# A change to a kernel

A Trainium2 kernel in raw Bass. Each change is traced through the code before it is run; then its result is given, and at the end why.

## The inputs

From the reference program:

~~~python
kernel_name = 'mk_cond_seq_d2_seqx_r2_79ede9'
~~~

The reference program's inputs, by name, type and shape:

~~~text
x: float32 [64, 128, 512]
cond_2048: float32 [64, 1024]
mask_BxSx1_fk1: float32 [64, 128, 1]
mask_BxS_ff1: float32 [64, 128]
L0_cond_ln_w: float32 [512]
L0_cond_ln_b: float32 [512]
L0_cond_Wq: float32 [512, 512]
L0_cond_bq: float32 [512]
L0_cond_Wk: float32 [512, 512]
L0_cond_bk: float32 [512]
L0_cond_Wv: float32 [512, 512]
L0_cond_bv: float32 [512]
L0_cond_W_emb: float32 [1024, 1024]
L0_cond_b_emb: float32 [1024]
L0_cond_ln2_w: float32 [512]
L0_cond_ln2_b: float32 [512]
L0_cond_W_out: float32 [512, 512]
L0_cond_b_out: float32 [512]
L1_cond_norm_w: float32 [512]
L1_cond_norm_b: float32 [512]
L1_cond_q_w: float32 [512, 512]
L1_cond_q_b: float32 [512]
L1_cond_k_w: float32 [512, 512]
L1_cond_k_b: float32 [512]
L1_cond_v_w: float32 [512, 512]
L1_cond_v_b: float32 [512]
L1_cond_emb_w: float32 [1024, 1024]
L1_cond_emb_b: float32 [1024]
L1_cond_sb_norm_w: float32 [512]
L1_cond_sb_norm_b: float32 [512]
L1_cond_out_w: float32 [512, 512]
L1_cond_out_b: float32 [512]
~~~

## The kernel

This version passes the check below. Parts that the changes do not touch are left out, as marked.

~~~python
from contextlib import ExitStack
from itertools import islice, zip_longest
import concourse.bass as bass
from concourse import mybir
F32 = mybir.dt.float32
F32R = mybir.dt.float32r
ALU = mybir.AluOpType
ACT = mybir.ActivationFunctionType
AX_X = mybir.AxisListType.X
P = 128
PAIR = 2
# ... lines 12 to 21 stand in the diff
    return pair * per + k
def f32(ap):
    return ap.bitcast(F32)
def build(nc, T, out):
    x_d, cond_d = T["x"], T["cond_2048"]
    B, S, D = x_d.shape
    TE = cond_d.shape[1]
    NP = B // PAIR
    C = D // P
    H0, H1 = 8, 16
    HC = H1 // C
    D0, D1 = D // H0, D // H1
    KE = TE // P
    assert S == P and D1 == 32 and D0 == 64 and NP > 4
    x1_d = nc.dram_tensor("x_between_layers", [B, S, D], F32).ap()
    mask_d = nc.dram_tensor("mask_parts", [2, 2, B, S], F32).ap()
    root = ExitStack()
    with root:
        def sem(name):
            return root.enter_context(nc.semaphore(name))
        def sb(ctx, name, shape, dt=F32):
            return ctx.enter_context(nc.sbuf_tensor(name, shape, dt))
        ps = [root.enter_context(nc.psum_tensor(f"bank{i}", [P, 512], F32)) for i in range(8)]
        w_hi = sb(root, "w_hi", [P, 4, C, D], F32R)
        w_lo = sb(root, "w_lo", [P, 4, C, D], F32R)
        ident = sb(root, "ident", [P, P])
        ones = sb(root, "ones", [1, P])
        bias_all = sb(root, "bias_all", [P, 3, D])
        half_gain = sb(root, "half_gain", [P, 2, C, B])
# ... lines 51 to 56 stand in the diff
        eps = sb(root, "eps", [P, 2])
        neg_half = sb(root, "neg_half", [P, 2])
        vec_rows = {}
        at = 0
# ... lines 61 to 66 left out
        n_vec = at
        def vcol(name, c):
# ... lines 69 to 74 left out
        raw1_in = [sem(f"raw1_in{n}") for n in range(4)]
        bias1_ps, stored0 = sem("bias1_ps"), sem("l0_stored")
        with ExitStack() as both:
            raw1 = [sb(both, f"raw1_{n}", [P, C, D]) for n in range(4)]
# ... lines 79 to 86 stand in the diff
                       [vcol("L1_cond_norm_b", c) for c in range(C)], stored0, B, NP, D, C, H0, D0)
            second_weights(nc, mats[1], T, sem, sb, ps, w_hi, w_lo, raw1, raw1_in, ones, bias_all, qk_bias, vec,
# ... lines 89 to 95 stand in the diff
    for c in range(C):
        last = nc.scalar.activation(w_hi[:, n, c, :], raw[n][:, c, :], ACT.Copy, scale=gain(c))
    return last
def low_part_of(nc, w_hi, w_lo, raw, n, C, gain):
    if gain is None:
        return nc.vector.tensor_tensor(w_lo[:, n], raw[n][:], f32(w_hi[:, n]), ALU.subtract)
    for c in range(C):
        last = nc.vector.scalar_tensor_tensor(w_lo[:, n, c, :], raw[n][:, c, :], gain(c), f32(w_hi[:, n, c, :]),
# ... lines 104 to 110 stand in the diff
        mask_in = sb(ctx, "mask_in", [B, 2, P])
        mask_top = sb(ctx, "mask_top", [B, 2])
        mask_hi = sb(ctx, "mask_hi", [B, 2, P], F32R)
        mask_lo = sb(ctx, "mask_lo", [B, 2, P], F32R)
        cond = sb(ctx, "cond", [B, KE * P])
        cond_tanh = sb(ctx, "cond_tanh", [B, KE * P])
# ... lines 117 to 124 left out
        shift = sb(ctx, "shift", [P, 2, C, B])
        small_in, small_in2 = sem("small_in"), sem("small_in2")
        bias_loaded = sem("bias_loaded0")
        raw_in = [sem(f"raw_in0_{n}") for n in range(4)]
        emb_in = [sem(f"emb_in{q}") for q in range(EMB_PARTS)]
        zeroed, cleared = sem("zeroed"), sem("cleared0")
        ident_ready = sem("ident_ready")
# ... lines 132 to 137 stand in the diff
        bias_all_ps = sem("bias_all_ps0")
        emb_ps, emb_copied = sem("emb_ps"), sem("emb_copied")
        emb_T_ps, emb_step = sem("emb_T_ps"), sem("emb_step")
        EMB_BANKS, EMB_T_BANKS = (4, 5), (2, 1)
        BIAS_BANKS = (3, 6, 7)
        off = vec_rows["L0_cond_ln_b"][0]
# ... lines 144 to 192 left out
        def _(act):
            act.wait_ge(small_in, 16 * len(loads))
            nc.scalar.activation(cond_tanh[:], cond[:], ACT.Tanh, scale=0.5).then_inc(tanh_ready, 1)
            act.wait_ge(vec_ps, 1)
            nc.scalar.activation(vec[:, 0:2 * C], ps[0][:, 0:2 * C], ACT.Copy).then_inc(vec_ready, 1)
            act.wait_ge(mask_ps, 1)
            nc.scalar.activation(mask_col[:], ps[1][:, 0:2 * B].rearrange("p (l b) -> p l b", l=2), ACT.Copy)
# ... lines 200 to 205 stand in the diff
                high_part(nc, w_hi, raw, n, C, gain(n)).then_inc(split, 1)
            act.wait_ge(vec_ps, 2)
            nc.scalar.activation(vec[:, 2 * C:n_vec], ps[0][:, 2 * C:n_vec], ACT.Copy).then_inc(vec_ready, 1)
            for k in range(3):
                act.wait_ge(bias_all_ps, k + 1)
                nc.scalar.activation(bias_all[:, k, :], ps[BIAS_BANKS[k]][:, :], ACT.Copy)
        @block.vector
        def _(dve):
# ... lines 214 to 217 left out
            dve.wait_ge(mask_ps, 1)
            nc.vector.tensor_scalar(mask_in[:], mask_in[:], -1.0, 1.0, ALU.mult, ALU.add).then_inc(mask_step, 1)
            dve.wait_ge(mask_step, 1)
            nc.vector.tensor_scalar(mask_in[:], mask_in[:], BIG, None, ALU.mult).then_inc(mask_step, 1)
# ... lines 222 to 246 left out
            for n, pre in enumerate((("L0_cond_b_emb", "L0_cond_ln2_w", "L0_cond_ln2_b"),
# ... lines 248 to 254 left out
                for c in range(C):
                    at = (c % 2) * P + (c // 2) * B
# ... lines 257 to 269 left out
                nc.vector.tensor_scalar(half_shift[:, n], shift[:, n], 0.5, None, ALU.mult).then_inc(emb_step, 1)
        @block.tensor
        def _(pe):
            pe.wait_ge(ident_ready, 1)
            pe.wait_ge(small_in, 16 * len(loads))
            nc.tensor.transpose(ps[0][:, 0:2 * C], vec_in[:], ident[0:2 * C, 0:2 * C]).then_inc(vec_ps, 1)
            for n in range(2):
                last = nc.tensor.transpose(ps[1][:, n * B:(n + 1) * B], mask_in[:, n, :], ident[0:B, 0:B])
            last.then_inc(mask_ps, 1)
            pe.wait_ge(cond_step, 1)
            for k in range(KE):
# ... lines 281 to 286 stand in the diff
                for c in range(C):
                    last = nc.tensor.matmul(ps[BIAS_BANKS[n]][0:1, :], vec[:, off + c:off + c + 1], raw[n][:, c, :],
                                            start=(c == 0), stop=(c == C - 1))
                last.then_inc(bias_ps, 1)
            pe.wait_ge(small_in2, 16 * len(loads2))
            rest = n_vec - 2 * C
            nc.tensor.transpose(ps[0][:, 2 * C:n_vec], vec_in2[:], ident[0:rest, 0:rest]).then_inc(vec_ps, 1)
# ... lines 294 to 299 stand in the diff
                last.then_inc(emb_T_ps, 1)
            for q in range(0, EMB_PARTS, 2):
                for t in range(2):
                    pe.wait_ge(emb_in[q + t], 16)
                at = (q % 4) // 2 * DE
                for k in range(KE):
                    for t in range(2):
                        last = nc.tensor.matmul(ps[EMB_BANKS[q // 4]][B * t:B * t + B, at:at + DE], cond_T[:, k, :],
                                                w_emb[(q + t) % EMB_RING][:, k, :], start=(k == 0),
                                                stop=(k == KE - 1), tile_position=(0, B * t))
# ... lines 310 to 318 left out
def second_weights(nc, mats, T, sem, sb, ps, w_hi, w_lo, raw, raw_in, ones, bias_all, qk_bias, vec, vec_rows, vcol,
# ... lines 320 to 385 left out
def run(steps):
    last = None
    for last in steps:
        pass
    return last
# ... lines 391 to 393 left out
def woven(one, other, n=None):
    for _ in islice(zip_longest(one, other), n):
        pass
# ... lines 397 to 402 left out
def layer0(nc, ctx, sem, sb, ps, x_d, x1_d, xr, x_in, w_hi, w_lo, ident, bias_all, key_bias,
           half_gain, half_shift, mask_col, mask_d, eps, neg_half, next_w, next_raw, next_in, next_bias_ps,
           next_norm_b, stored, B, NP, D, C, H, DH):
    Q, K, V, O = range(4)
    BQ, BV, BO = range(3)
    HB = 2
    DV = DH + 1
    DY = P + HB
    A_BANKS = (6, 2)
    xn = sb(ctx, "xn", [P, PAIR, D])
# ... lines 413 to 437 left out
    rstd = sb(ctx, "rstd", [P, PAIR])
# ... lines 439 to 442 left out
    mask_rows = sb(ctx, "mask_rows", [P, RING, PAIR * P], F32R)
# ... lines 444 to 453 left out
        def load_masks(pair, slot):
            for n, r in enumerate((64, 96)):
                sp.dma_start(f32(mask_rows[r:r + 1, slot, :]),
                             mask_d[0, n, bass.ds(pair * PAIR, PAIR)].rearrange("b t -> (b t)").unsqueeze(0))\
                    .then_inc(s["masks_in"], 16)
        load_masks(0, 0)
        load_masks(1, 1)
        for w, dst, arrived in zip(next_w, next_raw, next_in):
# ... lines 462 to 489 left out
        def norm(pair):
            pool.wait_ge(s["var"], seq(1, pair, 1))
            inverse_root(1, mv, ve, rstd, s["var_eps"], s["rstd"], pair)
# ... lines 493 to 540 left out
        def norm(pair, slot):
            dve.wait_ge(s["rstd"], seq(1, pair, 1))
            for b in range(PAIR):
                nc.vector.tensor_scalar(xn[:, b], xr[:, slot, b], mv[:, b, 0:1], rstd[:, b:b + 1], ALU.subtract,
                                        ALU.mult).then_inc(s["xn"], 1)
        def x_low(pair, banks):
            for b in range(PAIR):
                dve.wait_ge(s["xT_hi"], seq(PAIR, pair, b + 1))
                nc.vector.tensor_tensor(xT_lo[:, :, b, :], banks[b][:, :].rearrange("p (c t) -> p c t", c=C),
                                        f32(xT_hi[:, :, b, :]), ALU.subtract).then_inc(s["xT_lo"], 1)
# ... lines 551 to 661 left out
    def _(act):
        def x_high(pair, banks):
            for b in range(PAIR):
                act.wait_ge(s["xT_ps"], seq(PAIR, pair, b + 1))
                nc.scalar.activation(xT_hi[:, :, b, :], banks[b][:, :].rearrange("p (c t) -> p c t", c=C),
                                     ACT.Copy).then_inc(s["xT_hi"], 1)
        def key_exps(i):
            for j in range(2):
                act.wait_ge(s["k_neg"], seq(2, i, j + 1))
                for c in (2 * j, 2 * j + 1):
                    for b in range(PAIR):
                        at = (c - 2 * j) * PAIR * P + b * P
                        last = nc.scalar.activation(k_exp[:, c, b, :], ps[j][:, at:at + P], ACT.Exp,
                                                    bias=k_neg[:, c, b:b + 1])
# ... lines 676 to 679 left out
        def gates(prev):
            act.wait_ge(s["gains"], seq(1, prev, 1))
            for b in range(PAIR):
                act.wait_ge(s["z_ps"], seq(PAIR, prev, b + 1))
                for c in range(C):
                    last = nc.scalar.activation(g[:, b, c, :], ps[6 + b][:, c * P:(c + 1) * P], ACT.Identity,
                                                scale=gains[:, 0, c, b:b + 1], bias=gains[:, 1, c, b:b + 1])
# ... lines 687 to 719 left out
    def _(pe):
        pe.wait_ge(s["preset"], 2)
        def x_transposed(pair):
            for b in range(PAIR):
                pe.wait_ge(s["xn"], seq(PAIR, pair, b + 1))
                for c in range(C):
                    last = nc.tensor.transpose(ps[2 + b][:, c * P:(c + 1) * P], xn[:, b, c * P:(c + 1) * P], ident[:])
                last.then_inc(s["xT_ps"], 1)
# ... lines 728 to 733 left out
        def out_rows(prev, b):
            pe.wait_ge(s["h_lo"], seq(PAIR, prev, b + 1))
            done = None
            for done in project_rows(nc, w_hi, w_lo, O, h_hi, h_lo, b, ps[b], C):
                yield
            done.then_inc(s["o_ps"], 1)
        def weights_turned(i, b):
            pe.wait_ge(s["q_exp"], seq(PAIR, i, b + 1))
            pe.wait_ge(s["v"], seq(PAIR, i, PAIR))
            for c in range(C):
                done = nc.tensor.transpose(ps[(6, 4)[b]][:, c * P:(c + 1) * P], q_exp[:, b, c * P:(c + 1) * P],
                                           ident[:])
            done.then_inc(s["q_tr"], 1)
            for c in range(C):
                done = nc.tensor.transpose(ps[(7, 5)[b]][:, c * P:(c + 1) * P], k_exp[:, c, b, :], ident[:])
            done.then_inc(s["k_tr"], 1)
        x_transposed(0)
        def body(i, first, more, last):
            pe.wait_ge(s["masks_in"], 64 if first else seq(32, i, 32))
            for f in range(C):
                dst = ps[f // 2][:, (f % 2) * PAIR * P:(f % 2 + 1) * PAIR * P]
# ... lines 755 to 758 left out
                done = run(project_features(nc, w_hi, w_lo, K, f, xT_hi, xT_lo, dst, C, False))
# ... lines 760 to 775 left out
            outputs1 = () if first else out_rows(i - 1, 1)
            run(islice(outputs1, 7))
            for b in range(PAIR):
# ... lines 779 to 782 left out
                for c in range(C):
                    for r in range(2):
                        rows = slice(DH * r, DH * r + DH)
                        done = nc.tensor.matmul(ps[A_BANKS[b]][rows, c * DV:(c + 1) * DV], k_rows[:, b, c, rows],
                                                v[:, b, 2 * c + r, :], start=True, stop=True,
                                                tile_position=(0, DH * r))
                done.then_inc(s["att_ps"], 1)
            run(outputs1)
            for b in range(PAIR):
                banks = ((4, 5), (6, 7))[b]
                pe.wait_ge(s["att"], seq(PAIR, i, b + 1))
                for c in range(C):
                    done = nc.tensor.matmul(ps[banks[c // 2]][:, (c % 2) * DY:(c % 2 + 1) * DY], qT[:, b, c, :],
                                            att[:, b, c, :], start=True, stop=True)
                done.then_inc(s["y_ps"], 1)
# ... lines 798 to 807 left out
        next_bias(0)
        z_transposed(NP - 1)
        next_bias(1)
# ... lines 811 to 817 stand in the diff
    HY = H // 2
# ... lines 819 to 832 stand in the diff
    g = sb(ctx, "g1", [P, PAIR, C, P])
    th = sb(ctx, "th1", [P, PAIR, C, P])
# ... lines 835 to 837 left out
    y_out = sb(ctx, "y_out", [P, PAIR, D])
# ... lines 839 to 844 left out
    rstd = sb(ctx, "rstd1", [P, PAIR])
    rstd_y = sb(ctx, "rstd_y1", [P, PAIR])
    gains = sb(ctx, "gains1", [P, 2, C, PAIR])
    mask_now = sb(ctx, "mask_now1", [P, PAIR])
    v_bias = sb(ctx, "v_bias1", [P, PAIR, D])
# ... lines 850 to 897 stand in the diff
                sp.wait_ge(s["stored"], seq(16 * PAIR, i - 1, 16 * PAIR))
# ... lines 899 to 904 stand in the diff
        sp.wait_ge(s["stored"], seq(16 * PAIR, NP - 1, 16 * PAIR))
    @block.gpsimd
    def _(pool):
        def end_rstd(prev, b):
            pool.wait_ge(s["y_var"], seq(PAIR, prev, b + 1))
            nc.gpsimd.tensor_tensor(ve_y[:, b:b + 1], mv_y[:, b, 1:2], eps[:, 0:1], ALU.add).then_inc(s["y_var_eps"], 1)
            pool.wait_ge(s["y_var_eps"], seq(PAIR, prev, b + 1))
            nc.gpsimd.tensor_tensor(rstd_y[:, b:b + 1], ve_y[:, b:b + 1], neg_half[:, 0:1],
                                    ALU.pow).then_inc(s["y_rstd"], 1)
        def end_gains(prev):
            nc.gpsimd.tensor_copy(gains[:, 0], half_gain[:, 1, :, bass.ds(prev * PAIR, PAIR)])
            nc.gpsimd.tensor_copy(gains[:, 1], half_shift[:, 1, :, bass.ds(prev * PAIR, PAIR)]).then_inc(s["gains"], 1)
        def norm(pair):
            pool.wait_ge(s["var"], seq(1, pair, 1))
            nc.gpsimd.tensor_tensor(ve[:], mv[:, :, 1], eps[:], ALU.add).then_inc(s["var_eps"], 1)
            pool.wait_ge(s["var_eps"], seq(1, pair, 1))
            nc.gpsimd.tensor_tensor(rstd[:], ve[:], neg_half[:], ALU.pow).then_inc(s["rstd"], 1)
        def biases(pair, slot, first):
            pool.wait_ge(s["xn"], seq(PAIR, pair, PAIR))
            if not first:
                pool.wait_ge(s["top"], seq(PAIR * C, pair - 1, PAIR * C))
# ... lines 926 to 930 left out
            nc.gpsimd.tensor_copy(mask_now[:], mask_col[:, 1, bass.ds(pair * PAIR, PAIR)]).then_inc(s["masks"], 1)
            pool.wait_ge(s["masks"], seq(1, pair, 1))
            for b in range(PAIR):
# ... lines 934 to 943 stand in the diff
                norm(i + 1)
            if not first:
# ... lines 946 to 951 stand in the diff
        end_rstd(NP - 1, 1)
    @block.vector
    def _(dve):
        def row_stats(pair, slot):
            dve.wait_ge(x_in, seq(16, pair, 16) if not isinstance(pair, int) or pair > 0 else 32)
            for b in range(PAIR):
                nc.vector.bn_stats(stats[:, b], xr[:, slot, b]).then_inc(s["stats"], 1)
# ... lines 959 to 963 left out
        def norm(pair, slot):
            dve.wait_ge(s["rstd"], seq(1, pair, 1))
            for b in range(PAIR):
                nc.vector.tensor_scalar(xn[:, b], xr[:, slot, b], mv[:, b, 0:1], rstd[:, b:b + 1], ALU.subtract,
                                        ALU.mult).then_inc(s["xn"], 1)
        def x_low(pair, b):
# ... lines 970 to 989 stand in the diff
            dve.wait_ge(s["y_ps"], seq(PAIR, prev, b + 1))
            nc.vector.reciprocal(p_sum[:, b, :].rearrange("p (c a) -> p c a", c=C),
                                 ps[banks[1]][:, 0:P].rearrange("p (a r) -> p r a", a=HC)[:, 0:C, :])\
                .then_inc(s["p_sum"], 1)
            dve.wait_ge(s["p_sum"], seq(PAIR, prev, b + 1))
# ... lines 995 to 999 left out
            nc.vector.bn_stats(stats_y[:, b], z[:, b]).then_inc(s["y_stats"], 1)
            dve.wait_ge(s["y_stats"], seq(PAIR, prev, b + 1))
            nc.vector.tensor_copy(seen[:], eps[:, 0:1])
            nc.vector.bn_aggr(mv_y[:, b], stats_y[:, b]).then_inc(s["y_var"], 1)
        def values(i, b, first):
# ... lines 1005 to 1008 left out
            nc.vector.scalar_tensor_tensor(v[:, b, :, 0:DH], ps[V_BANKS[b]][:, :].rearrange("p (h d) -> p h d", h=H),
                                           mask_now[:, b:b + 1], v_bias[:, b].rearrange("p (h d) -> p h d", h=H),
                                           ALU.mult, ALU.add).then_inc(s["v"], 1)
        def end_norm(prev, b):
            dve.wait_ge(s["y_rstd"], seq(PAIR, prev, b + 1))
            nc.vector.tensor_scalar(z[:, b], z[:, b], mv_y[:, b, 0:1], rstd_y[:, b:b + 1], ALU.subtract,
                                    ALU.mult).then_inc(s["z"], 1)
        def end_silu(prev, b):
            dve.wait_ge(s["tanh"], seq(PAIR, prev, b + 1))
            nc.vector.scalar_tensor_tensor(hs[:, b], th[:, b], 1.0, g[:, b], ALU.add, ALU.mult).then_inc(s["silu"], 1)
        def low_part(prev, b):
            dve.wait_ge(s["h_hi"], seq(PAIR, prev, b + 1))
            nc.vector.tensor_tensor(h_lo[:, :, b, :], hs[:, b], f32(h_hi[:, :, b, :]),
                                    ALU.subtract).then_inc(s["h_lo"], 1)
        def end_add(prev, slot, b):
            if isinstance(prev, int) and prev > 0:
                dve.wait_ge(s["stored"], seq(16 * PAIR, prev - 1, 16 * PAIR))
            dve.wait_ge(s["o_ps"], seq(PAIR, prev, b + 1))
# ... lines 1027 to 1032 stand in the diff
            last = nc.vector.memset(one_col[:, c, c:c + 1], 1.0)
        last.then_inc(s["preset"], 1)
        nc.vector.memset(p_sum[:], 1.0).then_inc(s["out"], PAIR)
        norm(0, 0)
# ... lines 1037 to 1076 stand in the diff
        for b in range(PAIR):
            end_outputs(NP - 1, b)
            end_norm(NP - 1, b)
        for b in range(PAIR):
            end_silu(NP - 1, b)
        for b in range(PAIR):
            low_part(NP - 1, b)
        for b in range(PAIR):
            end_add(NP - 1, (NP - 1) % RING, b)
    @block.scalar
    def _(act):
        def x_high(pair, b):
# ... lines 1089 to 1113 stand in the diff
                                 ACT.Copy).then_inc(s["yT"], 1)
            nc.scalar.activation(prob[:, b, C, :], ps[Y_BANKS[b][1]][:, 0:P], ACT.Copy).then_inc(s["yT"], 1)
        def gate(prev, b):
# ... lines 1117 to 1119 left out
            for c in range(C):
                last = nc.scalar.activation(g[:, b, c, :], ps[Z_BANKS[b]][:, c * P:(c + 1) * P], ACT.Identity,
                                            scale=gains[:, 0, c, b:b + 1], bias=gains[:, 1, c, b:b + 1])
# ... lines 1123 to 1125 left out
            nc.scalar.activation(th[:, b], g[:, b], ACT.Tanh).then_inc(s["tanh"], 1)
        def h_high(prev, b):
            act.wait_ge(s["silu"], seq(PAIR, prev, b + 1))
# ... lines 1129 to 1167 stand in the diff
        shift_out(NP - 1, 1)
        exps(NP - 1, 0)
        exps(NP - 1, 1)
# ... lines 1171 to 1173 left out
            gate(NP - 1, b)
            tanh(NP - 1, b)
        for b in range(PAIR):
# ... lines 1177 to 1193 stand in the diff
                last = nc.tensor.transpose(ps[Z_BANKS[b]][:, c * P:(c + 1) * P], z[:, b, c * P:(c + 1) * P], ident[:])
            last.then_inc(s["z_ps"], 1)
        def out_rows(prev, b):
            pe.wait_ge(s["h_lo"], seq(PAIR, prev, b + 1))
            done = None
            for done in project_rows(nc, w_hi, w_lo, O, h_hi, h_lo, b, ps[O_BANKS[b]], C):
                yield
            done.then_inc(s["o_ps"], 1)
        def projected(i, n, chunks):
            for f in chunks:
                dst = ps[QK_BANKS[n][f // 2]][:, (f % 2) * PAIR * P:(f % 2 + 1) * PAIR * P]
                done = None
                for done in project_features(nc, w_hi, w_lo, n, f, xT_hi, xT_lo, dst, C, True):
# ... lines 1207 to 1231 stand in the diff
                for a in range(HC):
                    last = nc.tensor.matmul(ps[Y_BANKS[b][0]][DH * a:DH * a + DH, c * P:(c + 1) * P],
                                            v[:, b, HC * c + a, :], prob[:, b, HC * c + a, :], start=True, stop=True,
                                            tile_position=(0, DH * a))
            last.then_inc(s["yT_ps"], 1)
            for c in range(C):
                for a in range(HC):
                    last = nc.tensor.matmul(ps[Y_BANKS[b][1]][DH * a:DH * a + DH, 0:P], one_col[:, c, :],
                                            prob[:, b, HC * c + a, :], start=(c == 0), stop=(c == C - 1),
                                            tile_position=(0, DH * a))
            last.then_inc(s["yT_ps"], 1)
        def turned(prev, b):
            for q in range(C + 1):
                if q == 0 or q == C:
                    pe.wait_ge(s["yT"], seq(2 * PAIR, prev, 2 * b + (1 if q == 0 else 2)))
                dst = ps[Y_BANKS[b][0]][:, q * P:(q + 1) * P] if q < C else ps[Y_BANKS[b][1]][:, 0:P]
                last = nc.tensor.transpose(dst, prob[:, b, q, :], ident[:])
# ... lines 1249 to 1273 stand in the diff
                if not first and f % 2 == 0:
                    pe.wait_ge(s["top"], seq(PAIR * C, i - 1, C + f // 2 + 1))
                keys = projected(i, 1, (f,))
                if not first and f == 1:
                    run(islice(keys, 4))
# ... lines 1279 to 1282 left out
            run(projected(i, 0, (0, 1)))
            if not first:
                mixed(i - 1, 0)
            run(projected(i, 0, (2,)))
# ... lines 1287 to 1313 stand in the diff
            weight_scores(NP - 1, b)
        for b in range(PAIR):
            mixed(NP - 1, b)
        for b in range(PAIR):
            run(turned(NP - 1, b))
# ... lines 1319 to 1343 left out
~~~

## The check

Each version is built for the chip and then run in the instruction-level simulator with its race detector on. The run must end, and the outputs must be finite and agree with the reference within bounds. A version can fail by a data race, a semaphore race, a deadlock, NaN or inf, wrong values, a read of memory that it has not written, or a refusal by the build. The simulator fills memory that was never written with NaN and refuses most reads of bytes that still belong to an earlier tile. The race detector takes semaphore waits and drains, with what follows from them, as order. Queue order serves between TensorE's matmuls and transposes, except in the row-tile case below; on another engine it does not order a compute instruction's write after an earlier compute instruction's read, whatever the distance. It also counts as data races, when nothing orders them, two engines on one PSUM bank and 32-partition quadrant, reads included; two matmuls from different row tiles of one tiling mode into one bank and quadrant; and two Pool instructions in which different Q7 cores both read or both write the same 16 partitions, the cores being counted from each operand's start partition. A wait on an engine's compute instruction covers its earlier compute instructions. Most reads of SBUF or PSUM bytes last written under another tensor's name are refused, padding included.

## Change 1, to the kernel above

~~~diff
--- before.py
+++ after.py
@@ -12,10 +12,6 @@
 RING = 3
 BIG = -1000000.0
 EPS = 1e-5
-ROW_MASK = 96
-ROW_SHIFT = 98
-K_SCORE = 98
-K_SHIFTED = 99
 def load_rows(sp, x, xr, pair, slot, arrived):
     sp.dma_start(xr[:, slot], x[bass.ds(pair * PAIR, PAIR)].rearrange("b t d -> t b d")).then_inc(arrived, 16)
 def seq(per, pair, k):
@@ -51,6 +47,7 @@
         half_shift = sb(root, "half_shift", [P, 2, C, B])
         vec = sb(root, "vec", [P, 64])
         mask_col = sb(root, "mask_col", [P, 2, B])
+        mask_off = sb(root, "mask_off", [P, B])
         qk_bias = sb(root, "qk_bias", [P, 2, C])
         xr = sb(root, "xr", [P, RING, PAIR, D])
         x_in = [sem("l0_x_in"), sem("l1_x_in")]
@@ -79,8 +76,8 @@
             with ExitStack() as ctx:
                 key_bias = sb(ctx, "key_bias", [P, D], F32R)
                 setup(nc, mats[0], T, sem, sb, ps, ident, ones, w_hi, w_lo, bias_all, key_bias, half_gain,
-                      half_shift, vec, vec_rows, n_vec, vcol, mask_col, mask_d, eps, neg_half, x_d, xr, x_in[0],
-                      raw1, B, D, C, KE)
+                      half_shift, vec, vec_rows, n_vec, vcol, mask_col, mask_off, mask_d, eps, neg_half, x_d, xr,
+                      x_in[0], raw1, B, D, C, KE)
                 layer0(nc, ctx, sem, sb, ps, x_d, x1_d, xr, x_in[0], w_hi, w_lo, ident, bias_all, key_bias,
                        half_gain, half_shift, mask_col, mask_d, eps, neg_half,
                        [T[w] for w, _ in mats[1]], raw1, raw1_in, bias1_ps,
@@ -89,7 +86,7 @@
                            vec_rows, vcol, x1_d, xr, x_in[1], bias1_ps, stored0, B, D, C)
         with ExitStack() as ctx:
             layer1(nc, ctx, sem, sb, ps, x1_d, out, xr, x_in[1], w_hi, w_lo, ident, bias_all, qk_bias,
-                   half_gain, half_shift, mask_col, mask_d, eps, neg_half, B, NP, D, C, HC, H1, D1)
+                   half_gain, half_shift, mask_col, mask_off, mask_d, eps, neg_half, B, NP, D, C, HC, H1, D1)
 def high_part(nc, w_hi, raw, n, C, gain):
     if gain is None:
         return nc.scalar.activation(w_hi[:, n], raw[n][:], ACT.Copy)
@@ -104,7 +101,8 @@
                                               ALU.mult, ALU.subtract)
     return last
 def setup(nc, mats, T, sem, sb, ps, ident, ones, w_hi, w_lo, bias_all, key_bias, half_gain, half_shift,
-          vec, vec_rows, n_vec, vcol, mask_col, mask_d, eps, neg_half, x_d, xr, x_in, emb_room, B, D, C, KE):
+          vec, vec_rows, n_vec, vcol, mask_col, mask_off, mask_d, eps, neg_half, x_d, xr, x_in, emb_room, B, D, C,
+          KE):
     with ExitStack() as ctx:
         vec_in = sb(ctx, "vec_in", [2 * C, P])
         vec_in2 = sb(ctx, "vec_in2", [n_vec - 2 * C, P])
@@ -132,6 +130,7 @@
         consts_ready = sem("consts_ready")
         vec_ps, vec_ready = sem("vec_ps"), sem("vec_ready")
         mask_ps, mask_step, mask_out = sem("mask_ps"), sem("mask_step"), sem("mask_out")
+        mask_off_ready = sem("mask_off_ready")
         tanh_ready, cond_step = sem("tanh_ready"), sem("cond_step")
         cond_ps, cond_ready = sem("cond_ps"), sem("cond_ready")
         bias_ps, bias_step, split = sem("bias_ps0"), sem("bias_step0"), sem("split0")
@@ -200,6 +199,8 @@
             act.wait_ge(cond_ps, 1)
             nc.scalar.activation(cond_T[:], ps[2][:, 0:KE * B].rearrange("p (k b) -> p k b", k=KE),
                                  ACT.Copy, scale=0.5).then_inc(cond_ready, 1)
+            act.wait_ge(mask_ps, 2)
+            nc.scalar.activation(mask_off[:], ps[1][:, 2 * B:3 * B], ACT.Copy).then_inc(mask_off_ready, 1)
             act.wait_ge(vec_ready, 1)
             for n in range(4):
                 act.wait_ge(raw_in[n], 16)
@@ -281,6 +282,8 @@
                 last = nc.tensor.transpose(ps[2][:, k * B:(k + 1) * B], cond_tanh[:, k * P:(k + 1) * P],
                                            ident[0:B, 0:B])
             last.then_inc(cond_ps, 1)
+            pe.wait_ge(mask_step, 4)
+            nc.tensor.transpose(ps[1][:, 2 * B:3 * B], mask_in[:, 1, :], ident[0:B, 0:B]).then_inc(mask_ps, 1)
             pe.wait_ge(vec_ready, 1)
             for n in range(3):
                 pe.wait_ge(raw_in[n], 16)
@@ -294,6 +297,8 @@
             pe.wait_ge(cond_ready, 1)
             def emb_turned(n):
                 pe.wait_ge(emb_copied, n + 1)
+                if n == 1:
+                    pe.wait_ge(mask_off_ready, 1)
                 for c in range(C):
                     last = nc.tensor.transpose(ps[EMB_T_BANKS[n]][:, c * P:(c + 1) * P],
                                                emb_rows[:, c * P:(c + 1) * P], ident[:])
@@ -811,7 +816,7 @@
         for b in range(PAIR):
             run(out_rows(NP - 1, b))
 def layer1(nc, ctx, sem, sb, ps, x1_d, out, xr, x_in, w_hi, w_lo, ident, bias_all, qk_bias,
-           half_gain, half_shift, mask_col, mask_d, eps, neg_half, B, NP, D, C, HC, H, DH):
+           half_gain, half_shift, mask_col, mask_off, mask_d, eps, neg_half, B, NP, D, C, HC, H, DH):
     Q, K, V, O = range(4)
     BV, BO = 1, 2
     HB = 512 // P
@@ -819,14 +824,15 @@
     xn = sb(ctx, "xn1", [P, PAIR, D])
     xT_hi = sb(ctx, "xT_hi1", [P, C, PAIR, P], F32R)
     xT_lo = sb(ctx, "xT_lo1", [P, C, PAIR, P], F32R)
-    parts = sb(ctx, "parts", [P, 4, C, PAIR, P], F32R)
-    Q_LO, Q_HI, K_HI, K_LO = range(4)
-    HI, LO = (Q_HI, K_HI), (Q_LO, K_LO)
-    stack = sb(ctx, "stack", [P, 2, HC, C, PAIR, P], F32R)
+    qk = sb(ctx, "qk", [P, 2, C, PAIR, P])
+    mask_rows = sb(ctx, "mask_rows1", [P, PAIR * P], F32R)
+    mask_add = sb(ctx, "mask_add", [P, PAIR])
+    one_rows = sb(ctx, "one_rows", [P, P], F32R)
+    chunk_of = sb(ctx, "chunk_of", [P, DH])
     v = sb(ctx, "v1", [P, PAIR, H, DH])
     one_col = sb(ctx, "one_col", [P, C, DH])
-    top = sb(ctx, "top", [P, PAIR, H])
-    top_T = sb(ctx, "top_T", [H, PAIR, P], F32R)
+    top = sb(ctx, "top", [P, PAIR, P])
+    top_T = sb(ctx, "top_T", [P, PAIR, C, P], F32R)
     prob = sb(ctx, "prob", [P, PAIR, H, P])
     p_sum = sb(ctx, "p_sum", [P, PAIR, H])
     z = sb(ctx, "z1", [P, PAIR, D])
@@ -850,48 +856,31 @@
     seen = sb(ctx, "seen1", [P, 1])
     s = {n: sem("l1_" + n) for n in (
         "preset", "rows_preset", "stats", "var", "var_eps", "rstd", "xn", "xT_ps", "xT_hi", "xT_lo", "masks", "v_bias", "x_biased",
-        "qk_ps", "qk_hi", "qk_lo", "stack", "v_ps", "v", "s_ps", "top", "top_ps", "top_T",
-        "shift0", "shift1", "w_ps", "prob", "yT_ps", "yT", "y_ps", "p_sum", "y", "y_stats", "y_var", "y_var_eps", "y_rstd", "z",
+        "qk_ps", "k", "q", "masks_in", "mask_add", "v_ps", "v", "s_ps", "top", "top_ps", "top_T", "w_ps", "prob", "yT_ps", "yT", "y_ps", "p_sum", "y", "y_stats", "y_var", "y_var_eps", "y_rstd", "z",
         "z_ps", "gains", "g", "tanh", "silu", "h_hi", "h_lo", "o_ps", "out", "stored")}
-    STACK_DMAS = HC * 6 + 1
     QK_BANKS = ((0, 1), (2, 3))
     W_BANKS = (4, 5, 6, 7)
     Y_BANKS = ((4, 5), (6, 7))
-    V_BANKS = (2, 3)
+    V_BANKS = (4, 6)
     S_BANKS = (0, 1, 2, 3)
     S_ORDER = ((0, 1, 2, 3), (2, 3, 0, 1))
-    Z_BANKS = (4, 5)
-    O_BANKS = (4, 5)
+    Z_BANKS = (5, 4)
+    O_BANKS = (5, 4)
     X_BANKS = (7, 6)
-    T_BANKS = (7, 6)
-    Z_AFTER = 11
+    T_BANKS = (7, 0)
     block = ctx.enter_context(nc.Block())
     @block.sync
     def _(sp):
-        sp.wait_ge(s["rows_preset"], 1)
-        def restack(i, first):
-            if not first:
-                sp.wait_ge(s["w_ps"], seq(PAIR * C, i - 1, PAIR * C))
-            sp.dma_start(f32(stack[ROW_MASK:ROW_MASK + 2, 1]).rearrange("r a c b t -> r (a c) (b t)"),
-                         mask_d[1, :, bass.ds(i * PAIR, PAIR)].rearrange("r b t -> r (b t)").unsqueeze(1)
-                         .broadcast_to([2, H, PAIR * P])).then_inc(s["stack"], 16)
-            def rows(side, part, r):
-                for a in range(HC):
-                    sp.dma_start(f32(stack[DH * r:DH * r + DH, side, a]),
-                                 f32(parts[DH * a:DH * a + DH, part])).then_inc(s["stack"], 16)
-            sp.wait_ge(s["qk_hi"], seq(2 * C, i, C))
-            rows(1, K_HI, 0)
-            rows(1, K_HI, 1)
-            sp.wait_ge(s["qk_lo"], seq(2 * C, i, C))
-            rows(1, K_LO, 2)
-            sp.wait_ge(s["qk_hi"], seq(2 * C, i, 2 * C))
-            rows(0, Q_HI, 0)
-            rows(0, Q_HI, 2)
+        def load_masks(pair):
+            for a in range(HC):
+                sp.dma_start(f32(mask_rows[DH * a:DH * a + 2, :]),
+                             mask_d[1, :, bass.ds(pair * PAIR, PAIR)].rearrange("r b t -> r (b t)"))\
+                    .then_inc(s["masks_in"], 16)
         def store(prev, b):
             sp.wait_ge(s["out"], seq(PAIR, prev + 1, b + 1))
             sp.dma_start(out[prev * PAIR + b], y_out[:, b]).then_inc(s["stored"], 16)
+        load_masks(0)
         def body(i, first, more, last):
-            restack(i, first)
             if not first:
                 store(i - 1, 0)
                 store(i - 1, 1)
@@ -899,6 +888,10 @@
             if more:
                 sp.wait_ge(x_in, seq(16, i, 32))
                 load_rows(sp, x1_d, xr, i + 2, (i + 2) % RING, x_in)
+            if not last:
+                sp.wait_ge(s["s_ps"], seq(PAIR * C, i, PAIR * C))
+                sp.wait_ge(s["masks_in"], seq(16 * HC, i, 16 * HC))
+                load_masks(i + 1)
         bodies(sp, NP, body)
         store(NP - 1, 0)
         store(NP - 1, 1)
@@ -934,10 +927,12 @@
                 last = nc.gpsimd.tensor_tensor(v_bias[:, b], bias_all[:, BV, :],
                                                mask_now[:, b:b + 1].broadcast_to([P, D]), ALU.mult)
             last.then_inc(s["v_bias"], 1)
+        def mask_column(pair, first):
+            if not first:
+                pool.wait_ge(s["prob"], seq(PAIR * C, pair - 1, PAIR * C))
+            nc.gpsimd.tensor_copy(mask_add[:], mask_off[:, bass.ds(pair * PAIR, PAIR)]).then_inc(s["mask_add"], 1)
+        nc.gpsimd.memset(f32(one_rows[:]), 1.0).then_inc(s["rows_preset"], 1)
         norm(0)
-        pool.wait_ge(s["rstd"], 1)
-        nc.gpsimd.memset(f32(stack[ROW_MASK:ROW_MASK + 3]), 1.0).then_inc(s["rows_preset"], 1)
-        pool.wait_ge(s["rows_preset"], 1)
         def body(i, first, more, last):
             biases(i, i % RING, first)
             if not last:
@@ -946,6 +941,7 @@
                 end_rstd(i - 1, 0)
                 end_gains(i - 1)
                 end_rstd(i - 1, 1)
+            mask_column(i, first)
         bodies(pool, NP, body)
         end_rstd(NP - 1, 0)
         end_gains(NP - 1)
@@ -970,20 +966,23 @@
             dve.wait_ge(s["xT_hi"], seq(PAIR, pair, b + 1))
             nc.vector.tensor_tensor(xT_lo[:, :, b, :], ps[X_BANKS[b]][:, :].rearrange("p (c t) -> p c t", c=C),
                                     f32(xT_hi[:, :, b, :]), ALU.subtract).then_inc(s["xT_lo"], 1)
-        def qk_low(i, n, chunks):
-            for c in chunks:
+        def keys_out(i, first):
+            if not first:
+                dve.wait_ge(s["w_ps"], seq(PAIR * C, i - 1, PAIR * C))
+            for c in range(C):
                 if c % 2 == 0:
-                    dve.wait_ge(s["qk_hi"], seq(2 * C, i, (1 - n) * C + c + 2))
+                    dve.wait_ge(s["qk_ps"], seq(C, i, c // 2 + 1))
                 at = (c % 2) * PAIR * P
-                nc.vector.scalar_tensor_tensor(
-                    parts[:, LO[n], c].rearrange("p b t -> p (b t)"), ps[QK_BANKS[n][c // 2]][:, at:at + PAIR * P],
-                    qk_bias[:, n, c:c + 1], f32(parts[:, HI[n], c]).rearrange("p b t -> p (b t)"), ALU.add,
-                    ALU.subtract).then_inc(s["qk_lo"], 1)
+                done = nc.vector.tensor_scalar(qk[:, K, c].rearrange("p b t -> p (b t)"),
+                                               ps[QK_BANKS[K][c // 2]][:, at:at + PAIR * P], qk_bias[:, K, c:c + 1],
+                                               None, ALU.add)
+                if c % 2:
+                    done.then_inc(s["k"], 1)
         def maxima(i, b, banks):
-            for j in banks:
-                dve.wait_ge(s["s_ps"], seq(PAIR * C, i, b * C + S_ORDER[b].index(j) + 1))
-                nc.vector.tensor_reduce(top[:, b, :].rearrange("p (a c) -> p a c", c=C)[:, :, j],
-                                        ps[S_BANKS[j]][:, :].rearrange("p (h t) -> p h t", h=HB), AX_X, ALU.max,
+            for a in banks:
+                dve.wait_ge(s["s_ps"], seq(PAIR * C, i, b * C + S_ORDER[b].index(a) + 1))
+                nc.vector.tensor_reduce(top[:, b, DH * a:DH * a + C],
+                                        ps[S_BANKS[a]][:, :].rearrange("p (c t) -> p c t", c=C), AX_X, ALU.max,
                                         negate=True).then_inc(s["top"], 1)
         def end_outputs(prev, b):
             banks = Y_BANKS[b]
@@ -1027,6 +1026,8 @@
             dve.wait_ge(s["x_biased"], seq(1, prev, 1))
             nc.vector.tensor_tensor(y_out[:, b], ps[O_BANKS[b]][:, :], xr[:, slot, b], ALU.add).then_inc(s["out"], 1)
         row_stats(0, 0)
+        nc.vector.memset(top[:], 0.0)
+        nc.vector.reduce_sum(chunk_of[:], ident[:].rearrange("p (a r) -> p r a", a=HC), AX_X)
         nc.vector.memset(one_col[:], 0.0).then_inc(s["preset"], 1)
         dve.wait_ge(s["preset"], 1)
         for c in range(C):
@@ -1037,40 +1038,35 @@
         x_low(0, 0)
         x_low(0, 1)
         def body(i, first, more, last):
-            qk_low(i, 1, range(C))
             if not last:
                 row_stats(i + 1, (i + 1) % RING)
-            qk_low(i, 0, (0, 1))
+                norm(i + 1, (i + 1) % RING)
+            keys_out(i, first)
             if not first:
                 end_outputs(i - 1, 0)
-            qk_low(i, 0, (2, 3))
-            if not last:
-                norm(i + 1, (i + 1) % RING)
-            if not first:
                 end_norm(i - 1, 0)
                 end_outputs(i - 1, 1)
             values(i, 0, first)
-            if not first:
+            maxima(i, 0, (0,))
+            if not first:
+                end_silu(i - 1, 0)
                 end_norm(i - 1, 1)
-                end_silu(i - 1, 0)
+            maxima(i, 0, (1,))
+            if not first:
                 low_part(i - 1, 0)
             values(i, 1, first)
-            maxima(i, 0, (0,))
+            maxima(i, 0, (2, 3))
             if not first:
                 end_silu(i - 1, 1)
-            maxima(i, 0, (1,))
+            if not last:
+                x_low(i + 1, 0)
             if not first:
                 low_part(i - 1, 1)
-            maxima(i, 0, (2,))
-            if not last:
-                x_low(i + 1, 0)
-            maxima(i, 0, (3,))
-            if not first:
                 end_add(i - 1, (i - 1) % RING, 0)
-            maxima(i, 1, (2,))
+            maxima(i, 1, (2, 3))
             if not last:
                 x_low(i + 1, 1)
-            maxima(i, 1, (3, 0, 1))
+            maxima(i, 1, (0, 1))
             if not first:
                 end_add(i - 1, (i - 1) % RING, 1)
         bodies(dve, NP, body)
@@ -1089,25 +1085,24 @@
             act.wait_ge(s["xT_ps"], seq(PAIR, pair, b + 1))
             nc.scalar.activation(xT_hi[:, :, b, :], ps[X_BANKS[b]][:, :].rearrange("p (c t) -> p c t", c=C),
                                  ACT.Copy).then_inc(s["xT_hi"], 1)
-        def qk_high(i, n, chunks):
+        def queries_out(i, chunks):
             for c in chunks:
                 if c % 2 == 0:
-                    act.wait_ge(s["qk_ps"], seq(C, i, (1 - n) * 2 + c // 2 + 1))
+                    act.wait_ge(s["qk_ps"], seq(C, i, 2 + c // 2 + 1))
                 at = (c % 2) * PAIR * P
-                nc.scalar.activation(parts[:, HI[n], c].rearrange("p b t -> p (b t)"),
-                                     ps[QK_BANKS[n][c // 2]][:, at:at + PAIR * P], ACT.Identity,
-                                     bias=qk_bias[:, n, c:c + 1]).then_inc(s["qk_hi"], 1)
-        def query_low_rows(i):
-            act.wait_ge(s["qk_lo"], seq(2 * C, i, 2 * C))
+                done = nc.scalar.activation(qk[:, Q, c].rearrange("p b t -> p (b t)"),
+                                            ps[QK_BANKS[Q][c // 2]][:, at:at + PAIR * P], ACT.Identity,
+                                            bias=qk_bias[:, Q, c:c + 1])
+                if c % 2:
+                    done.then_inc(s["q"], 1)
+        def exps(prev, b):
+            if b == 0:
+                act.wait_ge(s["mask_add"], seq(1, prev, 1))
             for a in range(HC):
-                act.dma_start(f32(stack[DH:2 * DH, 0, a]),
-                              f32(parts[DH * a:DH * a + DH, Q_LO])).then_inc(s["stack"], 16)
-        def exps(prev, b):
-            for j in range(C):
-                act.wait_ge(s["w_ps"], seq(PAIR * C, prev, b * C + j + 1))
-                nc.scalar.activation(prob[:, b, HB * j:HB * j + HB, :],
-                                     ps[W_BANKS[j]][:, :].rearrange("p (h t) -> p h t", h=HB),
-                                     ACT.Exp).then_inc(s["prob"], 1)
+                act.wait_ge(s["w_ps"], seq(PAIR * C, prev, b * C + a + 1))
+                nc.scalar.activation(prob[:, b].rearrange("p (c a) t -> p c a t", c=C)[:, :, a, :],
+                                     ps[W_BANKS[a]][:, :].rearrange("p (c t) -> p c t", c=C),
+                                     ACT.Exp, bias=mask_add[:, b:b + 1]).then_inc(s["prob"], 1)
         def copy_yT(prev, b):
             act.wait_ge(s["yT_ps"], seq(2 * PAIR, prev, 2 * b + 2))
             nc.scalar.activation(prob[:, b, 0:C, :].rearrange("p h t -> p (h t)"), ps[Y_BANKS[b][0]][:, :],
@@ -1129,39 +1124,34 @@
             nc.scalar.activation(h_hi[:, :, b, :], hs[:, b], ACT.Copy).then_inc(s["h_hi"], 1)
         def shift_out(i, b):
             act.wait_ge(s["top_ps"], seq(PAIR, i, b + 1))
-            nc.scalar.activation(top_T[:, b, :], ps[T_BANKS[b]][0:H, 0:P], ACT.Copy).then_inc(s["top_T"], 1)
-            act.wait_ge(s["top_T"], seq(PAIR, i, b + 1))
-            act.dma_start(f32(stack[ROW_SHIFT:ROW_SHIFT + 1, 0, :, :, b, :]).rearrange("o a c t -> o (a c) t"),
-                          f32(top_T[:, b, :])).then_inc(s[f"shift{b}"], 16)
+            for c in range(C):
+                done = nc.scalar.activation(top_T[:, b, c, :], ps[T_BANKS[b]][:, 0:P], ACT.Copy,
+                                            scale=chunk_of[:, c:c + 1])
+            done.then_inc(s["top_T"], 1)
+        act.wait_ge(s["preset"], 1)
         x_high(0, 0)
         x_high(0, 1)
         def body(i, first, more, last):
             if not first:
                 shift_out(i - 1, 1)
-            qk_high(i, 1, (0, 1))
-            if not first:
                 exps(i - 1, 0)
-            qk_high(i, 1, (2, 3))
-            if not first:
                 exps(i - 1, 1)
-            qk_high(i, 0, (0, 1))
+            queries_out(i, (0, 1))
             if not first:
                 copy_yT(i - 1, 0)
-            qk_high(i, 0, (2, 3))
+            queries_out(i, (2, 3))
             if not first:
                 copy_yT(i - 1, 1)
-            query_low_rows(i)
-            if not first:
                 gate(i - 1, 0)
                 tanh(i - 1, 0)
-            if not first:
                 h_high(i - 1, 0)
-            if not first:
                 gate(i - 1, 1)
                 tanh(i - 1, 1)
+            if not last:
+                x_high(i + 1, 0)
+            if not first:
                 h_high(i - 1, 1)
             if not last:
-                x_high(i + 1, 0)
                 x_high(i + 1, 1)
             shift_out(i, 0)
         bodies(act, NP, body)
@@ -1177,17 +1167,11 @@
             h_high(NP - 1, b)
     @block.tensor
     def _(pe):
-        def x_transposed(pair, first):
-            for b in range(PAIR):
-                pe.wait_ge(s["xn"], seq(PAIR, pair, b + 1))
-                if not first:
-                    pe.wait_ge(s["y"], seq(PAIR, pair - 2, PAIR))
-                for c in range(C):
-                    last = nc.tensor.transpose(ps[X_BANKS[b]][:, c * P:(c + 1) * P], xn[:, b, c * P:(c + 1) * P],
-                                               ident[:])
-                    if c == C - 1:
-                        last.then_inc(s["xT_ps"], 1)
-                    yield
+        def x_transposed(pair, b):
+            pe.wait_ge(s["xn"], seq(PAIR, pair, b + 1))
+            for c in range(C):
+                last = nc.tensor.transpose(ps[X_BANKS[b]][:, c * P:(c + 1) * P], xn[:, b, c * P:(c + 1) * P], ident[:])
+            last.then_inc(s["xT_ps"], 1)
         def z_transposed(prev, b):
             pe.wait_ge(s["z"], seq(PAIR, prev, b + 1))
             for c in range(C):
@@ -1207,25 +1191,34 @@
                     yield
                 if f % 2:
                     done.then_inc(s["qk_ps"], 1)
-        def value_rows(i, b):
-            pe.wait_ge(s["qk_lo"], seq(2 * C, i, 2 * (b + 1)))
+        def value_rows(i, b, first):
+            if not first:
+                pe.wait_ge(s["y"], seq(PAIR, i - 1, b + 1))
             done = None
             for done in project_rows(nc, w_hi, w_lo, V, xT_hi, xT_lo, b, ps[V_BANKS[b]], C):
                 yield
             done.then_inc(s["v_ps"], 1)
+        def heads(dst, weights, moving, b, order, signal):
+            for c in range(C):
+                for a in order:
+                    rows = slice(DH * a, DH * a + DH)
+                    last = nc.tensor.matmul(ps[dst[a]][:, c * P:(c + 1) * P], qk[rows, weights, c, b, :],
+                                            qk[rows, moving, c, b, :], start=False, stop=(c == C - 1),
+                                            tile_position=(DH * a, 0))
+                    if c == C - 1:
+                        last.then_inc(signal, 1)
         def weight_scores(prev, b):
-            pe.wait_ge(s[f"shift{b}"], seq(16, prev, 16))
-            for j in range(C):
-                if b == 0 and j < 2:
-                    pe.wait_ge(s["out"], seq(PAIR, prev, j + 1))
-                if b == 0 and j == 2:
-                    pe.wait_ge(s["top_T"], seq(PAIR, prev, PAIR))
-                if b == 1:
-                    pe.wait_ge(s["prob"], seq(PAIR * C, prev, j + 1))
-                for a in range(HC):
-                    last = nc.tensor.matmul(ps[W_BANKS[j]][:, a * P:(a + 1) * P], stack[0:K_SHIFTED, 1, a, j, b, :],
-                                            stack[0:K_SHIFTED, 0, a, j, b, :], start=True, stop=True)
-                last.then_inc(s["w_ps"], 1)
+            pe.wait_ge(s["top_T"], seq(PAIR, prev, b + 1))
+            if b == 0:
+                pe.wait_ge(s["out"], seq(PAIR, prev, PAIR))
+            else:
+                pe.wait_ge(s["prob"], seq(PAIR * C, prev, C))
+            for a in range(HC):
+                rows = slice(DH * a, DH * a + C)
+                nc.tensor.matmul(ps[W_BANKS[a]][:, :], one_rows[rows, :],
+                                 top_T[rows, b].rearrange("p c t -> p (c t)"), start=True, stop=False,
+                                 tile_position=(DH * a, 0))
+            heads(W_BANKS, K, Q, b, range(HC), s["w_ps"])
         def mixed(prev, b):
             pe.wait_ge(s["prob"], seq(PAIR * C, prev, C + 2 * (b + 1)))
             for c in range(C):
@@ -1249,25 +1242,25 @@
                 if q == C:
                     last.then_inc(s["y_ps"], 1)
                 yield
-        def scores(i, b, banks):
+        def scores(i, b, first):
             if b == 0:
-                pe.wait_ge(s["stack"], seq(16 * STACK_DMAS, i, 16 * STACK_DMAS))
-            for j in banks:
-                if b == 0 and j >= 2:
-                    pe.wait_ge(s["v"], seq(PAIR, i, j - 1))
-                if b == 1:
-                    pe.wait_ge(s["top"], seq(PAIR * C, i, j + 1))
-                for a in range(HC):
-                    last = nc.tensor.matmul(ps[S_BANKS[j]][:, a * P:(a + 1) * P], stack[0:K_SCORE, 0, a, j, b, :],
-                                            stack[0:K_SCORE, 1, a, j, b, :], start=True, stop=True)
-                    if a == HC - 1:
-                        last.then_inc(s["s_ps"], 1)
-                    if a % 2:
-                        yield
+                pe.wait_ge(s["masks_in"], seq(16 * HC, i, 16 * HC))
+                pe.wait_ge(s["q"], seq(2, i, 2))
+                pe.wait_ge(s["k"], seq(2, i, 2))
+            else:
+                pe.wait_ge(s["top"], seq(PAIR * C, i, C))
+            for a in S_ORDER[b]:
+                rows = slice(DH * a, DH * a + 2)
+                nc.tensor.matmul(ps[S_BANKS[a]][:, :], one_rows[rows, :],
+                                 mask_rows[rows, b * P:(b + 1) * P].unsqueeze(1).broadcast_to([2, C, P]),
+                                 start=True, stop=False, tile_position=(DH * a, 0))
+            heads(S_BANKS, Q, K, b, S_ORDER[b], s["s_ps"])
         def shift_row(i, b):
             pe.wait_ge(s["top"], seq(PAIR * C, i, C * (b + 1)))
-            nc.tensor.transpose(ps[T_BANKS[b]][0:H, 0:P], top[:, b, :], ident[:]).then_inc(s["top_ps"], 1)
-        run(x_transposed(0, True))
+            nc.tensor.transpose(ps[T_BANKS[b]][:, 0:P], top[:, b, :], ident[:]).then_inc(s["top_ps"], 1)
+        for b in range(PAIR):
+            x_transposed(0, b)
+        pe.wait_ge(s["rows_preset"], 1)
         def body(i, first, more, last):
             pe.wait_ge(s["xT_lo"], seq(PAIR, i, PAIR))
             for f in range(C):
@@ -1287,27 +1280,32 @@
             woven(projected(i, 0, (3,)), () if first else turned(i - 1, 0))
             if not first:
                 mixed(i - 1, 1)
-            values0 = value_rows(i, 0)
+            values0 = value_rows(i, 0, first)
             run(islice(values0, 4))
             woven(values0, () if first else turned(i - 1, 1))
             if not first:
                 z_transposed(i - 1, 0)
-            values1 = value_rows(i, 1)
-            run(islice(values1, 4))
-            woven(values1, () if last else x_transposed(i + 1, first))
+            scores(i, 0, first)
+            run(value_rows(i, 1, first))
             if first:
                 pe.wait_ge(s["preset"], 2)
-            outputs0, scores0 = () if first else out_rows(i - 1, 0), scores(i, 0, S_ORDER[0])
+            pe.wait_ge(s["v"], seq(PAIR, i, 1))
             if not first:
                 z_transposed(i - 1, 1)
-            run(islice(scores0, 4))
-            woven(outputs0, scores0)
-            outputs1, scores1 = () if first else out_rows(i - 1, 1), scores(i, 1, S_ORDER[1])
-            woven(outputs1, scores1, 6)
+            if not last:
+                x_transposed(i + 1, 0)
+            if not first:
+                run(out_rows(i - 1, 0))
+            if not last:
+                pe.wait_ge(s["v"], seq(PAIR, i, PAIR))
+                x_transposed(i + 1, 1)
+            scores(i, 1, first)
+            outputs1 = () if first else out_rows(i - 1, 1)
+            run(islice(outputs1, 6))
             if not last:
                 pe.wait_ge(s["xT_lo"], seq(PAIR, i + 1, 1))
             shift_row(i, 0)
-            woven(outputs1, scores1)
+            run(outputs1)
         bodies(pe, NP, body)
         shift_row(NP - 1, 1)
         for b in range(PAIR):
~~~

### Trace

1. Hunks in order.
 - Constants: the four ROW_/K_ names go.
 - build: adds `mask_off` [P, B] and passes it to setup and layer1.
 - setup, semaphore: adds `mask_off_ready`.
 - setup, ACT: waits for `mask_ps` 2, then copies `ps[1][:, 2 * B:3 * B]` to `mask_off`.
 - setup, PE: waits for `mask_step` 4, then transposes `mask_in[:, 1, :]` into `ps[1][:, 2 * B:3 * B]`; `emb_turned(1)` waits for `mask_off_ready`.
 - layer1, buffers: `parts`/`stack` become `qk`, `mask_rows`, `mask_add`, `one_rows`, `chunk_of`; `top` and `top_T` are reshaped; V, Z, O and T banks are renumbered.
 - layer1, SP and Pool: the restack DMAs go, `load_masks` and `mask_column` come.
 - layer1, DVE: `keys_out`, new `maxima`, reordered body.
 - layer1, ACT: `queries_out`, `exps` with a bias, `shift_out` by scaled copies.
 - layer1, PE: row-tiled `heads`, with mask and shift rows as opening matmuls.

2. `mask_off` as data. ACT writes it from columns 2B to 3B. Its producer reads `mask_in` after `mask_step` 4. DVE gives steps 1 and 2 in printed lines; the lines for 3 and 4 are left out, so the value cannot be confirmed. `emb_turned(1)` writes bank 1 (`EMB_T_BANKS = (2, 1)`), and its new wait follows the `mask_off` copy. That end of bank 1 is closed.

3. The other end of bank 1: is the new transpose ordered after ACT's earlier read of the bank? That read is `nc.scalar.activation(mask_col[:], ps[1][:, 0:2 * B]...ACT.Copy)`, after `act.wait_ge(mask_ps, 1)`. It carries no increment, and the next statement is `act.wait_ge(cond_ps, 1)`. Its completion is therefore covered only by a later ACT increment; the first of these is `cond_ready`, on the `cond_T` copy. The `vec_ready` increment to 1 precedes the read and says nothing of it.

4. PE waits before the new transpose, all printed: `ident_ready` 1, `small_in`, `cond_step` 1, `mask_step` 4. `cond_ready` is waited for only much later, before the embeddings, and `vec_ready` comes after the new transpose. No direct wait on ACT's mask read exists.

5. Could order come through DVE? `mask_step` 1 follows `dve.wait_ge(mask_ps, 1)`, which is the PE increment that also releases ACT's read. DVE and ACT then run side by side. Steps 1 and 2 touch only `mask_in`. The full ACT program increments `tanh_ready`, `vec_ready`, `cond_ready` and `split`. `tanh_ready` and the first `vec_ready` precede the read. `split` and the second `vec_ready` now follow `act.wait_ge(mask_ps, 2)`, so they cannot lie ahead of the transpose that gives that increment without a deadlock. Only `cond_ready` could carry order, if the unprinted producers of steps 3 and 4 waited for it; the mask arithmetic shown has no use for `cond_T`. `cond_step` precedes `cond_ps`, and ACT needs `cond_ps` before `cond_ready`, so `cond_step` cannot carry it.

6. Do the two accesses collide? The columns are disjoint (0:2B read, 2B:3B written), but both span 128 partitions of bank 1. The Trainium skill's page on PSUM states that a TensorE write and a ScalarE read of one bank and quadrant collide even on disjoint columns, and that guarding must go by bank and quadrant. The check counts the pair unless semaphores order it, and time elapsed in four DVE steps is no order. In the earlier version the next write of bank 1 was `emb_turned(1)`, behind `pe.wait_ge(cond_ready, 1)`, whose increment does cover the mask read. The new write comes before that wait.

7. Layer 1, row tiles: in `scores`, row tile `DH * a` writes only bank `S_BANKS[a]`; in `weight_scores`, only `W_BANKS[a]`. The opening `start=True` matmul covers all 512 columns on 128 partitions, and the `heads` matmuls into that bank come from the same row tile. Two row tiles never share a bank within a group.

8. Layer 1, bank reuse. For `i = 1`: V bank 4 waits for `y` 1 and bank 6 for `y` 2; `z_transposed(0, 1)` into bank 4 follows `v` of batch 0; `x_transposed(2, 1)` into bank 6 follows both values. `shift_row(i, 0)` into bank 7 follows `xT_lo(i + 1, 1)`, and `shift_row(i - 1, 1)` into bank 0 follows all 8 maxima. `weight_scores(i - 1, 0)` waits for `out`, where the preset of 2 shifts the count so that the previous outputs from banks 5 and 4 are finished. These close.

9. Layer 1, values: `chunk_of[p, r]` is 1 where p mod 32 equals r, so `top_T` row 32a + c keeps only chunk c, and four rows of ones add the negated maximum of head (c, a). `top` is zeroed, with `preset` 1 waited for after it, so the 128-column transpose reads written bytes. `one_rows` is fully set by Pool, and PE waits for `rows_preset`. `mask_rows` is written only at rows 32a and 32a + 1, and only those are read.

10. Layer 1, reuse and progress. `load_masks(i + 1)` waits for `s_ps` 8(i + 1) and `masks_in` 64(i + 1) before overwriting. `keys_out` waits for all of `w_ps`, whose last increment follows the last matmul; `queries_out` follows `exps(i - 1, 1)`, which waits for the same. `mask_column` waits for all of `prob`. In the body, PE's early scores need `q` and `k`, which ACT and DVE give without needing those scores, so no cycle appears.

11. Weighing. The layer 1 rewrite holds on the printed lines. The first fault forecast is in setup: the second mask transpose writes PSUM bank 1 while nothing printed orders it after ACT's `mask_col` read of that bank. The remaining doubt is the unprinted lines around `mask_step` 3 and 4. The race detector is expected to report a PSUM bank conflict.

Verdict before the run: it fails with a data race (chance of passing: 14 in 100).

### Result

The version failed with a data race.

~~~text
PsumBankConflict: PSUM bank conflict (core 0): PE WRITE(bank1) and the earlier Activation READ(bank1) both use PSUM bank 1, partitions 0-31, and nothing orders them: the earlier instruction is Activation instruction #3 and engine PE is only synchronized with Activation instructions through #1.
Prior Instruction I-114 : ACT Activation wait:S[mask_ps]>=1 out=[dt.float32@mask_col_set:[[128, 128], [1, 128]]] in=[dt.float32@bank1_set:[[512, 128], [1, 128]], 0, 1, 0] func=ActivationFunctionType.Copy 
Current Instruction I-256 :  PE Matmult wait:S[mask_step]>=4 out=[dt.float32@bank1_set+128:[[512, 128], [1, 64]]] in=[dt.float32@ident_set:[[128, 64], [1, 64]], dt.float32@mask_in_set+128:[[256, 64], [1, 128]]] start_tensor_calc=True stop_tensor_calc=True is_transpose=True tile_size=(64, 128) tile_position=(0, 0)  update:S[mask_ps]++1
~~~

## Trying a fix

Step 6 found it: I-256 writes bank 1 while `mask_col`'s copy I-114, Activation instruction #3, may still read it; PE knows ACT only through #1. The transpose needs order after #3, and `cond_ready`, the next ACT increment, supplies it without waiting for `mask_ps` 2.

~~~diff
--- before.py
+++ after.py
@@ -284,4 +284,5 @@
             last.then_inc(cond_ps, 1)
             pe.wait_ge(mask_step, 4)
+            pe.wait_ge(cond_ready, 1)
             nc.tensor.transpose(ps[1][:, 2 * B:3 * B], mask_in[:, 1, :], ident[0:B, 0:B]).then_inc(mask_ps, 1)
             pe.wait_ge(vec_ready, 1)
~~~

The `cond_T` copy follows the `mask_col` copy on ACT, so its increment covers that read. It needs only `cond_ps`, which PE gives before the new wait, and ACT waits for `mask_ps` 2 afterwards: no cycle. The later wait for `cond_ready` stays harmless. What remains is a fault that the first one hid, in the large layer 1 rewrite or in the left-out lines behind `mask_step` 4; the printed order in both looks sound. Chance of passing: 77 in 100.

The patched version passed the check.

The run confirms in the simulator, not on a chip, that a wait for `cond_ready` orders the two uses of bank 1. This cures the fault and keeps the whole change. The transpose can no longer run beside the `cond_T` copy, and the statements behind it on PE wait too. The forecast's "It needs only `cond_ps`" is false: ACT first passes `small_in`, `vec_ps` 1 and `mask_ps` 1, none of which needs the transpose.

## Why change 1 failed

The check and the skill page on PSUM decide by bank and quadrant, not by column, so a write into unused columns of bank 1 still needs order after the earlier reads of that bank. Before the change `mask_col`'s read needed no increment of its own: bank 1's next printed write was in `emb_turned(1)`, behind PE's wait for `cond_ready`.

By the skill page, overlap of such a pair on a chip raises `PSUM_COLLISION` and can corrupt the read; whether the two would overlap in time is not run.

The trace in hindsight. The forecast was right. Steps 3 to 6 decided it. Step 5 is false in one list: "The full ACT program increments `tanh_ready`, `vec_ready`, `cond_ready` and `split`" omits `mask_off_ready`, which also comes after `act.wait_ge(mask_ps, 2)` and so changes nothing. Steps 2, 5 and 6 rested on unprinted producers of `mask_step` 3 and 4; the message settles that they carry no order from the ACT read. The patched version's pass settles, in the simulator, the layer 1 closures of steps 7 to 10.

To carry over. When a change adds a TensorE write into free columns of a PSUM bank already in use, look for order by waits or drains between it and every ScalarE or VectorE read or write of that bank and quadrant, earlier or later, above all those that carry no increment.
